# Residual linear layer with two per-example LoRA adapters, by seven-product block multiplication

A Trainium2 kernel in raw Bass, and a series of changes to it. Each change is traced through the code, then its result is given.

The kernel runs 224 steps: four groups of two batches, seven block products per group, eight output row blocks per product. SP loads weights and activations, the vector engine forms block sums, the scalar engine copies each main operand into an F32R high half and the vector engine subtracts to get the low half, and the tensor engine multiplies the halves into four PSUM banks. Between the main matmuls it also multiplies background chunks: 32 image chunks that push the first adapter through the dense layer and the second adapter, then 64 chunks that project the activations to rank space. Some early buffers share bytes with later ones, through the `early` stack or as slices of `sums`. Ordering between the five engine programs comes from counted semaphores.

## The inputs

The reference program's inputs, by name, type and shape:

~~~text
x: float32 [8, 512, 2048]
itok_B_4_50: int32 [8]
itok_B_0_23: int32 [8]
L0_cond_A: float32 [64, 2048, 16]
L0_cond_B: float32 [64, 16, 2048]
L1_cond_W: float32 [2048, 2048]
L1_cond_b: float32 [2048]
L1_cond_lora_As: float32 [32, 2048, 16]
L1_cond_lora_Bs: float32 [32, 16, 2048]
~~~

## The kernel

This version passes the check below.

~~~python
from contextlib import ExitStack
import concourse.bass as bass
from concourse import mybir
F32 = mybir.dt.float32
F32R = mybir.dt.float32r
I32 = mybir.dt.int32
ALU = mybir.AluOpType
ACT = mybir.ActivationFunctionType
P = 128
NB = 8
T = 512
D = 2048
C = D // P
R = 16
SCALE1 = 32.0 / R
DMA = 16
GROUPS = NB // 2
PRODUCTS = 7
H = C // 2
CH = H // 2
PER_GROUP = PRODUCTS * H
STEPS = GROUPS * PER_GROUP
W_BLOCKS = [((1, 0), (0, 0)), ((0, 0), (1, 1)), ((0, 0), (0, 1)), ((0, 0), None),
            ((0, 1), (1, 1)), ((1, 1), None), ((1, 0), (1, 1))]
W_SIGN = [ALU.subtract, ALU.add, ALU.add, None, ALU.subtract, None, ALU.add]
W_IDENTITY = [-1.0, 2.0, 1.0, 1.0, -1.0, 1.0, 1.0]
COPIED = [0, 1, 4]
RELEASED = [1, 2, 3, 4, 5, 6]
SUMMED = [0, 1, 2, 4, 6]
KEPT_IN = {0: 1, 1: 1, 2: 1, 4: 1, 6: 1}
STAGED = [1, 2, 3, 5, 6]
STREAMED = [2, 3, 5, 6]
RANKED = [3, 4, 5, 6]
W_ONES, W_TWOS, W_PARTS = 3, 2, 2
X_PARTS = 6
BANKS = 4
X_LOAD_AT = (0, 1, 3, 5)
X_SUM_AT = (1, 3, 5, 6)
X_SPLIT_AT = (2, 4, 7, 7)
def split_at(p):
    return X_SPLIT_AT if p > 1 else (4, 5, 7, 7)
IMAGE = 32
ROWS_SPLIT_AT = (5, 8, 11, 14)
def where(s):
    g, rest = divmod(s, PER_GROUP)
    return (g, *divmod(rest, H))
def turn(n):
    return 2 * (n // 2) + 1 - n % 2
def background(s):
    if s >= STEPS:
        return []
    g, i, o = where(s)
    if g:
        places = (0, 2, 4, 6)
        return [IMAGE + 16 * g + 4 * i + places.index(o)] if i < 4 and o in places else []
    if 4 <= s <= 16:
        counts = (2, 3, 2, 3, 2, 3, 2, 3, 2, 3, 2, 3, 2)
        first = sum(counts[:s - 4])
        return list(range(first, first + counts[s - 4]))
    if 19 <= s <= 22:
        return [IMAGE + 2 * (s - 19), IMAGE + 2 * (s - 19) + 1]
    return [IMAGE + 8 + s - 24] if 24 <= s <= 31 else []
def chunk(z):
    return (None, z) if z < IMAGE else (turn((z - IMAGE) // 8), (z - IMAGE) % 8)
def streamed(z):
    n, k = chunk(z)
    return n is None or (k < 4) == (n % 2 == 1)
STEP_OF = {z: s for s in range(STEPS) for z in background(s)}
STREAM = {z: y for y, z in enumerate(z for z in sorted(STEP_OF) if streamed(z))}
CHUNK_OF_STREAM = {y: z for z, y in STREAM.items()}
def raw_slot(y):
    return y % 3 if y < IMAGE else y % 2
def raw_loads(y):
    return sum(raw_slot(u) == raw_slot(y) for u in range(y + 1))
def raw_before(y):
    return max((u for u in range(y) if raw_slot(u) == raw_slot(y)), default=None)
FIRST = {STEP_OF[IMAGE + 8 * turn(n)]: n for n in range(NB)}
LAST = {STEP_OF[IMAGE + 8 * turn(n) + 7]: n for n in range(NB)}
IMAGE_LAST = {STEP_OF[8 * j + 7]: j for j in range(4)}
RANK_SPLIT = {(2, 7): 3, (4, 0): 4, (5, 0): 5, (6, 0): 6}
def has_sum(s):
    g, i, o = where(s)
    return s >= 0 and i in SUMMED and g <= KEPT_IN[i]
def is_made(s):
    return s >= 0 and (has_sum(s) or where(s)[1] not in SUMMED)
def made_before(s):
    return sum(is_made(t) for t in range(s))
def loads_of_one(s):
    return s // W_ONES + (s % W_ONES > 0)
def loads_of_two(k):
    return k // W_TWOS + (k % W_TWOS > 0)
def copied_before(s):
    return sum(where(t)[1] in COPIED for t in range(s))
def released_before(s):
    return sum(where(t)[1] in RELEASED for t in range(s))
def keeps_sum(s):
    return has_sum(s) and where(s)[0] == KEPT_IN[where(s)[1]]
def sums_before(s):
    return sum(has_sum(t) for t in range(s))
SUM_STEPS = [s for s in range(STEPS) if has_sum(s)]
def kept_in_slot(s):
    return sum(keeps_sum(t) for t in range(s % W_ONES, s + 1, W_ONES))
def rank_number(g, i):
    return len(RANKED) * g + RANKED.index(i)
def staged_number(p, r):
    g, i = divmod(p, PRODUCTS)
    return CH * (len(STAGED) * g + STAGED.index(i)) + r
def loads_in_slot(p, r):
    g, i = divmod(p, PRODUCTS)
    return 2 * (len(STREAMED) * g + STREAMED.index(i)) + r // 2
def last_staged(p, r):
    q = CH * p + r - 2
    while q // CH % PRODUCTS not in STAGED:
        q -= CH
    return q
def build(nc, x, ids0, ids1, a0_down, b0, w, w_rows, bias, a1, b1, identity, mask, w_sums, images, out):
    with ExitStack() as ctx:
        def sb(name, shape, dt, stack=ctx):
            return stack.enter_context(nc.sbuf_tensor(name, shape, dt))
        def bank(name):
            return ctx.enter_context(nc.psum_tensor(name, [P, T], F32))
        def sem(name):
            return ctx.enter_context(nc.semaphore(name))
        resident = [sb(f"resident{k}", [P, H, T], F32) for k in range(2)]
        x_stage = [sb(f"x_stage{k}", [P, 2, T], F32) for k in range(2)]
        w_one = [sb(f"w_one{k}", [P, H, P], F32) for k in range(W_ONES)]
        w_two = [sb(f"w_two{k}", [P, H, P], F32) for k in range(W_TWOS)]
        w_hi = [sb(f"w_hi{k}", [P, H, P], F32R) for k in range(W_PARTS)]
        w_lo = [sb(f"w_lo{k}", [P, H, P], F32R) for k in range(W_PARTS)]
        bg_raw = [sb(f"bg_raw{k}", [P, 2, T], F32) for k in range(2)]
        bg_hi = [sb(f"bg_hi{k}", [P, 2, T], F32R) for k in range(2)]
        bg_lo = [sb(f"bg_lo{k}", [P, 2, T], F32R) for k in range(2)]
        down_raw = [sb(f"down_raw{k}", [P, C, R], F32) for k in range(2)]
        sums = [sb(f"sums{k}", [P, H, T], F32) for k in range(3)]
        x_hi = [sb(f"x_hi{k}", [P, 2, T], F32R) for k in range(4)]
        x_lo = [sb(f"x_lo{k}", [P, 2, T], F32R) for k in range(4)]
        with ExitStack() as early:
            a1_raw = sb("a1_raw", [P, NB, C, R], F32, early)
            a0_raw = sb("a0_raw", [P, NB, C, R], F32, early)
            a0_hi = sb("a0_hi", [P, C, NB, R], F32R, early)
            a0_lo = sb("a0_lo", [P, C, NB, R], F32R, early)
            across_hi, across_lo = (sb(f"across_{k}", [P, P], F32R, early) for k in ("hi", "lo"))
            sb("before_image", [P, 2 * P], F32, early)
            image = sb("image", [P, T], F32, early)
            rows_hi, rows_lo = (sb(f"rows_{k}", [P, T], F32R, early) for k in ("hi", "lo"))
        for k in (4, 5):
            x_hi.append(sb(f"x_hi{k}", [P, 2, T], F32R))
            x_lo.append(sb(f"x_lo{k}", [P, 2, T], F32R))
        down = sb("down", [P, C, 4, 2, R], F32R)
        rank_raw = sb("rank_raw", [96, D // 2], F32)
        rank_w = sb("rank_w", [96, D // 2], F32R)
        rank_x = [sb(f"rank_x{k}", [96, T], F32R) for k in range(2)]
        rank_sum = sb("rank_sum", [2 * R, T], F32)
        sb("after_images", [P, 4 * P], F32)
        identity_sb = sb("identity_sb", [P, P], F32R)
        bias_sb = sb("bias_sb", [P, C], F32)
        ids_sb = sb("ids_sb", [1, 2, NB], I32)
        mask_sb = sums[1][:, 0, 0:P]
        across = sums[1][:, 1, 0:P]
        b1_rows = sums[1][:, H - 1, :]
        bg_raw.append(sums[0][:, H - 2:H, :])
        a1_cols = sums[1][:, CH - 1:H - 1, :].rearrange("p o t -> p (o t)")
        acc = [bank(f"acc{k}") for k in range(BANKS)]
        down_ps = bank("down_ps")
        image_ps = [bank(f"image_ps{k}") for k in range(2)]
        ids_loaded = sem("ids_loaded")
        bias_loaded = sem("bias_loaded")
        a0_loaded = sem("a0_loaded")
        a1_loaded = sem("a1_loaded")
        mask_loaded = sem("mask_loaded")
        b1_rows_loaded = sem("b1_rows_loaded")
        identity_loaded = sem("identity_loaded")
        a1_ready = sem("a1_ready")
        across_done = sem("across_done")
        across_made = sem("across_made")
        across_ready = sem("across_ready")
        a0_hi_ready = sem("a0_hi_ready")
        a0_ready = sem("a0_ready")
        across_hi_ready = sem("across_hi_ready")
        rows_hi_ready = sem("rows_hi_ready")
        rows_ready = sem("rows_ready")
        b1_rows_used = sem("b1_rows_used")
        image_ready = sem("image_ready")
        image_stored = sem("image_stored")
        first_loaded = [sem(f"first_loaded{h}") for h in range(2)]
        first_summed = sem("first_summed")
        first_hi_ready = sem("first_hi_ready")
        first_ready = sem("first_ready")
        w_one_loaded = [sem(f"w_one_loaded{k}") for k in range(W_ONES)]
        w_two_loaded = [sem(f"w_two_loaded{k}") for k in range(W_TWOS)]
        w_summed = sem("w_summed")
        w_made = sem("w_made")
        w_kept = [sem(f"w_kept{k}") for k in range(W_ONES)]
        w_hi_ready = sem("w_hi_ready")
        w_ready = sem("w_ready")
        resident_loaded = [[sem(f"resident_loaded{k}_{r}") for r in range(CH)] for k in range(2)]
        x_loaded = [sem(f"x_loaded{k}") for k in range(2)]
        x_summed = sem("x_summed")
        x_hi_ready = sem("x_hi_ready")
        x_ready = sem("x_ready")
        x_used = sem("x_used")
        step_done = sem("step_done")
        copied = sem("copied")
        first_added = sem("first_added")
        bank_free = sem("bank_free")
        out_stored = [sem(f"out_stored{o}") for o in range(H)]
        bg_loaded = [sem(f"bg_loaded{k}") for k in range(3)]
        bg_hi_ready = sem("bg_hi_ready")
        bg_ready = sem("bg_ready")
        bg_used = sem("bg_used")
        down_loaded = sem("down_loaded")
        down_hi_ready = sem("down_hi_ready")
        down_ready = sem("down_ready")
        down_copied = sem("down_copied")
        down_added = sem("down_added")
        rank_x_hi_ready = sem("rank_x_hi_ready")
        rank_x_ready = sem("rank_x_ready")
        rank_loaded = sem("rank_loaded")
        rank_hi_ready = sem("rank_hi_ready")
        rank_ready = sem("rank_ready")
        rank_done = sem("rank_done")
        block = ctx.enter_context(nc.Block())
        def f32(ap):
            return ap.bitcast(F32)
        def x_chunk(n, k, r):
            return x[n][:, H * k + 2 * r:H * k + 2 * r + 2, :]
        def x_source(p, r):
            i = p % PRODUCTS
            if i in STAGED:
                return x_stage[r % 2][:, :, :]
            return resident[1 if i == 0 else 0][:, 2 * r:2 * r + 2, :]
        def bg_source(z):
            n, k = chunk(z)
            if streamed(z):
                return bg_raw[raw_slot(STREAM[z])][:, :, :]
            return resident[n % 2][:, 2 * (k % 4):2 * (k % 4) + 2, :]
        def rank_side(i):
            return (0 if i in (5, 6) else 1), (1 if i in (4, 5) else 0)
        @block.sync
        def _(sp):
            def load_w(s):
                g, i, o = where(s)
                one, two = W_BLOCKS[i]
                if s >= W_ONES:
                    sp.wait_ge(w_ready, s - W_ONES + 1)
                    if keeps_sum(s - W_ONES):
                        sp.wait_ge(w_kept[s % W_ONES], DMA * kept_in_slot(s - W_ONES))
                if two and not has_sum(s):
                    made = PER_GROUP * KEPT_IN[i] + s % PER_GROUP
                    sp.wait_ge(w_kept[made % W_ONES], DMA * kept_in_slot(made))
                    source = w_sums[SUMMED.index(i), o]
                else:
                    source = w[H * one[1] + o][:, H * one[0]:H * (one[0] + 1), :]
                sp.dma_start(w_one[s % W_ONES][:, :, :], source).then_inc(w_one_loaded[s % W_ONES], DMA)
                if has_sum(s):
                    k = sums_before(s)
                    if k >= W_TWOS:
                        sp.wait_ge(w_summed, k - W_TWOS + 1)
                    sp.dma_start(w_two[k % W_TWOS][:, :, :], w[H * two[1] + o][:, H * two[0]:H * (two[0] + 1), :])\
                      .then_inc(w_two_loaded[k % W_TWOS], DMA)
            def keep_sum(s):
                if keeps_sum(s):
                    sp.wait_ge(w_made, made_before(s) + 1)
                    sp.dma_start(w_sums[SUMMED.index(where(s)[1]), where(s)[2]], w_one[s % W_ONES][:, :, :])\
                      .then_inc(w_kept[s % W_ONES], DMA)
            def load_resident(g, k, r):
                if g:
                    sp.wait_ge(x_summed, staged_number(PRODUCTS * (g - 1) + 5 + k, r) + 1)
                sp.dma_start(resident[k][:, 2 * r:2 * r + 2, :], x_chunk(2 * g + k, k, r))\
                  .then_inc(resident_loaded[k][r], DMA)
            def load_x(p, r):
                g, i = divmod(p, PRODUCTS)
                if i not in STREAMED:
                    return
                sp.wait_ge(x_ready, last_staged(p, r) + 1)
                source = x_chunk(2 * g + 1, 0, r) if i < 4 else x_chunk(2 * g, 1, r)
                sp.dma_start(x_stage[r % 2][:, :, :], source).then_inc(x_loaded[r % 2], DMA)
            def load_bg(z):
                if not streamed(z):
                    return
                y = STREAM[z]
                if raw_before(y) is not None:
                    sp.wait_ge(bg_ready, CHUNK_OF_STREAM[raw_before(y)] + 1)
                n, k = chunk(z)
                source = w_rows[k // 8][:, 2 * (k % 8):2 * (k % 8) + 2, :] if n is None \
                    else x_chunk(n, 1 - n % 2, k % 4)
                k = raw_slot(y)
                sp.dma_start(bg_raw[k][:, :, :], source).then_inc(bg_loaded[k], DMA)
            def store(s):
                g, i, o = where(s)
                if i not in RANKED:
                    return
                side, half = rank_side(i)
                k = rank_number(g, i)
                sp.wait_ge(bank_free, released_before(s) + 1)
                if k:
                    sp.wait_ge(out_stored[o], DMA * k)
                sp.dma_start(out[C * (2 * g + side) + H * half + o], sums[(2, 1, 2, 0)[i - 3]][:, o, :])\
                  .then_inc(out_stored[o], DMA)
            def adapter(n, table):
                a = sp.value_load(ids_sb[0:1, 1, n:n + 1], min_val=0, max_val=table.shape[0] - 1)
                return table[bass.ds(a, 1)]
            for h in range(2):
                half = slice(CH * h, CH * (h + 1))
                for tile, (k, q) in zip((w_one[0], w_two[0]), W_BLOCKS[0]):
                    sp.dma_start(tile[:, half, :], w[H * q][:, H * k:H * (k + 1), :][:, half, :])\
                      .then_inc(first_loaded[h], DMA)
                load_resident(0, 1, h)
            for r in (2, 3):
                load_resident(0, 1, r)
            load_w(1)
            load_w(2)
            for r in range(2):
                load_resident(0, 0, r)
            for s in range(STEPS):
                g, i, o = where(s)
                p = PRODUCTS * g + i
                keep_sum(s + 1)
                if o in X_LOAD_AT and p + 1 < PRODUCTS * GROUPS:
                    load_x(p + 1, X_LOAD_AT.index(o))
                if s + W_ONES < STEPS:
                    load_w(s + W_ONES)
                if s == 0:
                    for r in (2, 3):
                        load_resident(0, 0, r)
                    sp.wait_ge(ids_loaded, 2 * DMA)
                if s in (0, 1):
                    for n in range(4 * s, 4 * s + 4):
                        sp.dma_start(a1_raw[:, n, :, :], adapter(n, a1).rearrange("u p c r -> (u p) c r"))\
                          .then_inc(a1_loaded, DMA)
                if s == 3:
                    sp.dma_start(mask_sb, mask).then_inc(mask_loaded, DMA)
                    sp.dma_start(bias_sb[:, :], bias).then_inc(bias_loaded, DMA)
                if g + 1 < GROUPS and i == 5 and o < CH:
                    load_resident(g + 1, 0, o)
                if g + 1 < GROUPS and i == 6 and o < 2:
                    load_resident(g + 1, 1, 2 * o)
                    load_resident(g + 1, 1, 2 * o + 1)
                if s >= 2:
                    store(s - 2)
                for z in background(s + 2):
                    if s + 2 < PER_GROUP:
                        load_bg(z)
                for z in background(s + 3):
                    if s + 3 >= PER_GROUP:
                        load_bg(z)
            for s in (STEPS - 2, STEPS - 1):
                store(s)
            for o in range(H):
                sp.wait_ge(out_stored[o], DMA * 4 * GROUPS)
        @block.gpsimd
        def _(pool):
            def adapter(layer, n, table):
                a = pool.value_load(ids_sb[0:1, layer, n:n + 1], min_val=0, max_val=table.shape[0] - 1)
                return table[bass.ds(a, 1)]
            def load_down(n):
                if turn(n):
                    pool.wait_ge(down_ready, turn(n))
                pool.dma_start(down_raw[0][:, :, :], adapter(0, n, b0).rearrange("u p c r -> (u p) c r"))\
                    .then_inc(down_loaded, DMA)
                pool.dma_start(down_raw[1][:, :, :], adapter(1, n, a1).rearrange("u p c r -> (u p) c r"))\
                    .then_inc(down_loaded, DMA)
            def load_rank(g, i):
                side, half = rank_side(i)
                n, cols = 2 * g + side, slice(D // 2 * half, D // 2 * (half + 1))
                if rank_number(g, i):
                    pool.wait_ge(rank_ready, rank_number(g, i))
                pool.wait_ge(image_stored, DMA * 4)
                up = adapter(1, n, b1).rearrange("u r d -> (u r) d")[:, cols]
                for row in range(0, 96, 2 * R):
                    pool.dma_start(rank_raw[row:row + R, :], images[R * n:R * (n + 1), cols])\
                        .then_inc(rank_loaded, DMA)
                    pool.dma_start(rank_raw[row + R:row + 2 * R, :], up).then_inc(rank_loaded, DMA)
            def load_rows(j):
                cols = slice(T * j, T * (j + 1))
                if j:
                    pool.wait_ge(rows_ready, j)
                for n in range(NB):
                    pool.dma_start(b1_rows[R * n:R * (n + 1), :], adapter(1, n, b1).rearrange("u r d -> (u r) d")[:, cols])\
                        .then_inc(b1_rows_loaded, DMA)
            def keep_image(j):
                pool.wait_ge(image_ready, j + 1)
                pool.dma_start(images[:, T * j:T * (j + 1)], image[:, :]).then_inc(image_stored, DMA)
            pool.dma_start(identity_sb[:, :], identity).then_inc(identity_loaded, DMA)
            pool.dma_start(ids_sb[:, 0, :], ids0).then_inc(ids_loaded, DMA)
            pool.dma_start(ids_sb[:, 1, :], ids1).then_inc(ids_loaded, DMA)
            pool.wait_ge(ids_loaded, 2 * DMA)
            for n in range(NB):
                pool.dma_start(a0_raw[:, n, :, :], adapter(0, n, a0_down).rearrange("u p c r -> (u p) c r"))\
                    .then_inc(a0_loaded, DMA)
            for j in range(4):
                load_rows(j)
                if j:
                    keep_image(j - 1)
            for s in range(STEPS):
                g, i, o = where(s)
                if s + 4 in FIRST:
                    load_down(FIRST[s + 4])
                if s - 1 in IMAGE_LAST and IMAGE_LAST[s - 1] == 3:
                    keep_image(3)
                if i + 1 in RANKED and o == 3:
                    load_rank(g, i + 1)
        @block.tensor
        def _(pe):
            def multiply_chunk(z):
                pe.wait_ge(bg_ready, z + 1)
                n, k = chunk(z)
                hi, lo = bg_hi[z % 2], bg_lo[z % 2]
                if n is None:
                    j, k = divmod(k, 8)
                    ps = image_ps[j % 2]
                    if k == 0 and j >= 2:
                        pe.wait_ge(image_ready, j - 1)
                    if z == 0:
                        pe.wait_ge(a0_ready, 1)
                    for u in range(2):
                        c = 2 * k + u
                        wa = [t[:, c, :, :].rearrange("p n r -> p (n r)") for t in (a0_hi, a0_lo)]
                        pe.matmul(ps[:, :], wa[0], hi[:, u, :], start=(c == 0), stop=False)
                        pe.matmul(ps[:, :], wa[1], hi[:, u, :], start=False, stop=False)
                        if c // BANKS == j:
                            part = ps[:, P * (c % BANKS):P * (c % BANKS + 1)]
                            pe.matmul(part, wa[0], identity_sb[:, :], start=False, stop=False)
                            pe.matmul(part, wa[1], identity_sb[:, :], start=False, stop=False)
                        mm = pe.matmul(ps[:, :], wa[0], lo[:, u, :], start=False, stop=(c == C - 1))
                    mm.then_inc(bg_used, 1)
                    if k == (4 if j else 6):
                        pe.wait_ge(across_ready, 1)
                        pe.wait_ge(rows_ready, j + 1)
                        hi, lo = across_hi[:, :], across_lo[:, :]
                        pe.matmul(ps[:, :], hi, rows_hi[:, :], start=False, stop=False)
                        pe.matmul(ps[:, :], lo, rows_hi[:, :], start=False, stop=False)
                        pe.matmul(ps[:, :], hi, rows_lo[:, :], start=False, stop=False).then_inc(b1_rows_used, 1)
                    return
                if k == 0:
                    pe.wait_ge(down_ready, turn(n) + 1)
                    if turn(n):
                        pe.wait_ge(down_added, turn(n))
                for u in range(2):
                    c = 2 * k + u
                    weights = down[:, c, :, :, :].rearrange("p h l r -> p (h l r)")
                    pe.matmul(down_ps[:, :], weights, hi[:, u, :], start=(c == 0), stop=False)
                    mm = pe.matmul(down_ps[:, :], weights, lo[:, u, :], start=False, stop=(c == C - 1))
                mm.then_inc(bg_used, 1)
            def add_rank(s):
                g, i, o = where(s)
                if i not in RANKED:
                    return
                side, half = rank_side(i)
                if o == 0:
                    pe.wait_ge(rank_ready, rank_number(g, i) + 1)
                    pe.wait_ge(rank_x_ready, turn(2 * g + side) + 1)
                if i == 4:
                    pe.wait_ge(copied, copied_before(s) + 1)
                elif i != 6:
                    pe.wait_ge(first_added, 16 * g + 8 * (i // 5) + o + 1)
                pe.matmul(acc[s % BANKS][:, :], rank_w[:, P * o:P * (o + 1)], rank_x[side][:, :],
                          start=False, stop=True, skip_group_check=True).then_inc(rank_done, 1)
            def step(s):
                g, i, o = where(s)
                p = PRODUCTS * g + i
                ps, ws = acc[s % BANKS], s % W_PARTS
                zs = background(s)
                if s >= BANKS:
                    before = where(s - BANKS)[1]
                    if before in (0, 1):
                        pe.wait_ge(copied, copied_before(s - BANKS) + 1)
                    elif before in RELEASED:
                        pe.wait_ge(bank_free, released_before(s - BANKS) + 1)
                if s:
                    pe.wait_ge(w_ready, s + 1)
                else:
                    pe.wait_ge(first_ready, 1)
                for c in range(H):
                    if s == 0 and c == CH:
                        pe.wait_ge(w_ready, 1)
                    q = CH * p + c // 2
                    if o == 0 and c % 2 == 0:
                        pe.wait_ge(x_ready, q + 1)
                    hi, lo = x_hi[q % X_PARTS][:, c % 2, :], x_lo[q % X_PARTS][:, c % 2, :]
                    pe.matmul(ps[:, :], w_hi[ws][:, c, :], hi, start=(c == 0), stop=False)
                    pe.matmul(ps[:, :], w_hi[ws][:, c, :], lo, start=False, stop=False)
                    mm = pe.matmul(ps[:, :], w_lo[ws][:, c, :], hi, start=False, stop=(c == H - 1))
                    if o == H - 1 and c in (1, 3):
                        mm.then_inc(x_used, 1)
                    if c == H - 1:
                        mm.then_inc(step_done, 1)
                    if c == 1 and len(zs) > 0:
                        multiply_chunk(zs[0])
                    if c == 3 and s >= 1:
                        add_rank(s - 1)
                    if c == 5 and len(zs) > 1:
                        multiply_chunk(zs[1])
                    if c == 6 and len(zs) > 2:
                        multiply_chunk(zs[2])
            for s in range(5):
                step(s)
            pe.wait_ge(a0_loaded, NB * DMA)
            pe.wait_ge(a1_ready, 1)
            for c in range(C):
                mm = pe.matmul(down_ps[:, 0:P], a1_cols[:, P * c:P * (c + 1)], a0_raw[:, :, c, :], start=(c == 0), stop=(c == C - 1))
            mm.then_inc(across_done, 1)
            for s in range(5, STEPS):
                step(s)
            add_rank(STEPS - 1)
        @block.scalar
        def _(act):
            def split_w(s):
                g, i, o = where(s)
                if is_made(s):
                    act.wait_ge(w_made, made_before(s) + 1)
                else:
                    act.wait_ge(w_one_loaded[s % W_ONES], DMA * loads_of_one(s))
                if s >= W_PARTS:
                    act.wait_ge(step_done, s - W_PARTS + 1)
                act.activation(w_hi[s % W_PARTS][:, :, :], w_one[s % W_ONES][:, :, :], ACT.Copy).then_inc(w_hi_ready, 1)
            def split_x(p, r):
                i, q = p % PRODUCTS, CH * p + r
                if i in STAGED:
                    act.wait_ge(x_summed, staged_number(p, r) + 1)
                else:
                    act.wait_ge(resident_loaded[1 if i == 0 else 0][r], DMA * (p // PRODUCTS + 1))
                if q >= X_PARTS:
                    before, part = divmod(q - X_PARTS, CH)
                    if part < 2:
                        act.wait_ge(x_used, 2 * before + part + 1)
                    else:
                        act.wait_ge(step_done, H * (before + 1))
                if q == 4:
                    act.wait_ge(a1_ready, 1)
                if q == 5:
                    act.wait_ge(across_done, 1)
                    act.wait_ge(a0_ready, 1)
                act.activation(x_hi[q % X_PARTS][:, :, :], x_source(p, r), ACT.Copy).then_inc(x_hi_ready, 1)
            def copy(s):
                g, i, o = where(s)
                if i not in COPIED:
                    return
                if i == 1:
                    act.wait_ge(bank_free, released_before(s) + 1)
                else:
                    act.wait_ge(step_done, s + 1)
                stored = 4 * g + (-1, -2, None, None, 1)[i]
                if stored > 0:
                    act.wait_ge(out_stored[o], DMA * stored)
                act.activation(sums[1 if i == 1 else 2][:, o, :], acc[s % BANKS][:, :], ACT.Copy).then_inc(copied, 1)
            def split_bg(z):
                n, k = chunk(z)
                if streamed(z):
                    y = STREAM[z]
                    act.wait_ge(bg_loaded[raw_slot(y)], DMA * raw_loads(y))
                else:
                    act.wait_ge(resident_loaded[n % 2][k % 4], DMA * (n // 2 + 1))
                if z >= 2:
                    act.wait_ge(bg_used, z - 1)
                act.activation(bg_hi[z % 2][:, :, :], bg_source(z), ACT.Copy).then_inc(bg_hi_ready, 1)
            def split_down(n):
                act.wait_ge(down_loaded, 2 * DMA * (turn(n) + 1))
                if turn(n):
                    act.wait_ge(down_added, turn(n))
                else:
                    act.wait_ge(bg_used, IMAGE)
                act.activation(down[:, :, 0, 0, :], down_raw[0][:, :, :], ACT.Copy)
                act.activation(down[:, :, 0, 1, :], down_raw[1][:, :, :], ACT.Copy, scale=SCALE1).then_inc(down_hi_ready, 1)
            def copy_down(n):
                act.wait_ge(bg_used, IMAGE + 8 * (turn(n) + 1))
                if turn(n) == 0:
                    act.wait_ge(image_stored, 4 * DMA)
                else:
                    act.wait_ge(rank_x_ready, turn(n))
                act.activation(rank_sum[:, :], down_ps[2 * R:4 * R, :], ACT.Copy).then_inc(down_copied, 1)
            def split_rank_x(n):
                act.wait_ge(down_added, turn(n) + 1)
                if n >= 2:
                    act.wait_ge(rank_done, 32 * (n // 2) - (0 if n % 2 == 0 else 16))
                act.activation(rank_x[n % 2][0:2 * R, :], rank_sum[:, :], ACT.Copy)
                act.activation(rank_x[n % 2][2 * R:4 * R, :], rank_sum[:, :], ACT.Copy).then_inc(rank_x_hi_ready, 1)
            def split_rank(g, i):
                m = rank_number(g, i)
                act.wait_ge(rank_loaded, 6 * DMA * (m + 1))
                if m:
                    act.wait_ge(rank_done, H * m)
                act.activation(rank_w[:, :], rank_raw[:, :], ACT.Copy).then_inc(rank_hi_ready, 1)
            act.wait_ge(w_made, 1)
            act.activation(w_hi[0][:, 0:CH, :], w_one[0][:, 0:CH, :], ACT.Copy).then_inc(first_hi_ready, 1)
            split_x(0, 0)
            act.wait_ge(w_summed, 1)
            act.activation(w_hi[0][:, CH:H, :], w_one[0][:, CH:H, :], ACT.Copy).then_inc(w_hi_ready, 1)
            for r in range(1, CH):
                split_x(0, r)
            split_w(1)
            for s in range(STEPS):
                g, i, o = where(s)
                p = PRODUCTS * g + i
                if s >= 1 and where(s - 1)[1] != 1:
                    copy(s - 1)
                if 1 <= s < STEPS - 1:
                    split_w(s + 1)
                if s >= 1 and where(s - 1)[1] == 1:
                    copy(s - 1)
                if s == 2:
                    act.wait_ge(a0_loaded, NB * DMA)
                    act.activation(a0_hi[:, :, :, :], a0_raw[:, :, :, :].rearrange("p n c r -> p c n r"), ACT.Copy)\
                       .then_inc(a0_hi_ready, 1)
                if s == 3:
                    act.wait_ge(a1_loaded, NB * DMA)
                    act.activation(a1_cols.rearrange("p (c n r) -> p c n r", c=C, n=NB),
                                   a1_raw[:, :, :, :].rearrange("p n c r -> p c n r"), ACT.Copy).then_inc(a1_ready, 1)
                if o in split_at(p + 1)[:2] and p + 1 < PRODUCTS * GROUPS:
                    split_x(p + 1, split_at(p + 1).index(o))
                if s - 1 in LAST:
                    copy_down(LAST[s - 1])
                if s + 1 in FIRST:
                    split_down(FIRST[s + 1])
                if s:
                    for z in background(s + 1):
                        split_bg(z)
                if s in ROWS_SPLIT_AT:
                    j = ROWS_SPLIT_AT.index(s)
                    act.wait_ge(b1_rows_loaded, NB * DMA * (j + 1))
                    if j:
                        act.wait_ge(b1_rows_used, j)
                    act.activation(rows_hi[:, :], b1_rows, ACT.Copy).then_inc(rows_hi_ready, 1)
                if s - 1 in LAST:
                    split_rank_x(LAST[s - 1])
                if (i, o) in RANK_SPLIT:
                    split_rank(g, RANK_SPLIT[i, o])
                if o == X_SPLIT_AT[2] and p + 1 < PRODUCTS * GROUPS:
                    split_x(p + 1, 2)
                    split_x(p + 1, 3)
        @block.vector
        def _(dve):
            def make_w(s):
                if s >= STEPS or not is_made(s):
                    return
                g, i, o = where(s)
                one = w_one[s % W_ONES]
                dve.wait_ge(w_one_loaded[s % W_ONES], DMA * loads_of_one(s))
                if has_sum(s):
                    k = sums_before(s)
                    dve.wait_ge(w_two_loaded[k % W_TWOS], DMA * loads_of_two(k))
                    dve.tensor_tensor(one[:, :, :], one[:, :, :], w_two[k % W_TWOS][:, :, :], W_SIGN[i])\
                       .then_inc(w_summed, 1)
                    dve.wait_ge(w_summed, k + 1)
                dve.scalar_tensor_tensor(out=one[:, o, :], in0=f32(identity_sb[:, :]), scalar=W_IDENTITY[i],
                                         in1=one[:, o, :], op0=ALU.mult, op1=ALU.add).then_inc(w_made, 1)
            def split_w(s):
                dve.wait_ge(w_hi_ready, s + 1)
                dve.tensor_tensor(w_lo[s % W_PARTS][:, :, :], w_one[s % W_ONES][:, :, :],
                                  f32(w_hi[s % W_PARTS][:, :, :]), ALU.subtract).then_inc(w_ready, 1)
            def sum_x(p, r):
                g, i = divmod(p, PRODUCTS)
                if i not in STAGED:
                    return
                stage, cs = x_stage[r % 2][:, :, :], slice(2 * r, 2 * r + 2)
                if i == 1:
                    for k in range(2):
                        dve.wait_ge(resident_loaded[k][r], DMA * (g + 1))
                    if last_staged(p, r) >= 0:
                        dve.wait_ge(x_ready, last_staged(p, r) + 1)
                    dve.tensor_tensor(stage, resident[0][:, cs, :], resident[1][:, cs, :], ALU.add).then_inc(x_summed, 1)
                    return
                dve.wait_ge(x_loaded[r % 2], DMA * (loads_in_slot(p, r) + 1))
                dve.tensor_tensor(stage, stage, resident[1 if i in (3, 6) else 0][:, cs, :],
                                  ALU.subtract if i in (2, 6) else ALU.add).then_inc(x_summed, 1)
            def split_x(p, r):
                q = CH * p + r
                dve.wait_ge(x_hi_ready, q + 1)
                dve.tensor_tensor(x_lo[q % X_PARTS][:, :, :], x_source(p, r),
                                  f32(x_hi[q % X_PARTS][:, :, :]), ALU.subtract).then_inc(x_ready, 1)
            def split_bg(z):
                dve.wait_ge(bg_hi_ready, z + 1)
                dve.tensor_tensor(bg_lo[z % 2][:, :, :], bg_source(z), f32(bg_hi[z % 2][:, :, :]), ALU.subtract)\
                   .then_inc(bg_ready, 1)
            def add(s):
                g, i, o = where(s)
                ps = acc[s % BANKS][:, :]
                a0, b1, mid = (t[:, o, :] for t in sums)
                if i in (1, 2, 3, 5):
                    dve.wait_ge(step_done, s + 1)
                if i == 1:
                    dve.wait_ge(copied, copied_before(s - H) + 1)
                    if g:
                        dve.wait_ge(out_stored[o], DMA * 4 * g)
                    elif o == H - 2:
                        dve.wait_ge(bg_ready, IMAGE - 2)
                    dve.tensor_tensor(a0, mid, ps, ALU.add).then_inc(bank_free, 1)
                if i == 2:
                    dve.wait_ge(copied, copied_before(s - H) + 1)
                    dve.tensor_tensor(b1, b1, ps, ALU.add).then_inc(bank_free, 1)
                if i == 3:
                    dve.tensor_tensor(b1, b1, ps, ALU.subtract).then_inc(first_added, 1)
                if i == 5:
                    dve.wait_ge(copied, copied_before(s - H) + 1)
                    dve.tensor_tensor(a0, a0, ps, ALU.subtract).then_inc(first_added, 1)
            def complete(s):
                g, i, o = where(s)
                if i not in RANKED:
                    return
                tile, f = sums[(2, 1, 2, 0)[i - 3]][:, o, :], H * rank_side(i)[1] + o
                if rank_number(g, i) == 0 and o == 0:
                    dve.wait_ge(bias_loaded, DMA)
                dve.wait_ge(rank_done, H * rank_number(g, i) + o + 1)
                dve.scalar_tensor_tensor(out=tile, in0=acc[s % BANKS][:, :], scalar=bias_sb[:, f:f + 1], in1=tile,
                                         op0=ALU.add, op1=ALU.add).then_inc(bank_free, 1)
            def split_down(n):
                dve.wait_ge(down_hi_ready, turn(n) + 1)
                dve.tensor_tensor(down[:, :, 1, 0, :], down_raw[0][:, :, :], f32(down[:, :, 0, 0, :]), ALU.subtract)
                dve.scalar_tensor_tensor(out=down[:, :, 1, 1, :], in0=down_raw[1][:, :, :], scalar=SCALE1,
                                         in1=f32(down[:, :, 0, 1, :]), op0=ALU.mult, op1=ALU.subtract)\
                   .then_inc(down_ready, 1)
            def add_down(n):
                dve.wait_ge(down_copied, turn(n) + 1)
                dve.tensor_tensor(rank_sum[:, :], down_ps[0:2 * R, :], rank_sum[:, :], ALU.add).then_inc(down_added, 1)
            def split_rank_x(n):
                dve.wait_ge(rank_x_hi_ready, turn(n) + 1)
                dve.tensor_tensor(rank_x[n % 2][4 * R:6 * R, :], rank_sum[:, :], f32(rank_x[n % 2][0:2 * R, :]),
                                  ALU.subtract).then_inc(rank_x_ready, 1)
            def split_rank(g, i):
                dve.wait_ge(rank_hi_ready, rank_number(g, i) + 1)
                lo = rank_w[2 * R:4 * R, :]
                dve.tensor_tensor(lo, rank_raw[2 * R:4 * R, :], f32(lo), ALU.subtract).then_inc(rank_ready, 1)
            def sum_half(h):
                half = slice(CH * h, CH * (h + 1))
                dve.wait_ge(first_loaded[h], 2 * DMA)
                dve.tensor_tensor(w_one[0][:, half, :], w_one[0][:, half, :], w_two[0][:, half, :], W_SIGN[0])\
                   .then_inc(w_summed if h else first_summed, 1)
            def split_half(h):
                half = slice(CH * h, CH * (h + 1))
                if h:
                    dve.wait_ge(w_hi_ready, 1)
                else:
                    dve.wait_ge(first_hi_ready, 1)
                dve.tensor_tensor(w_lo[0][:, half, :], w_one[0][:, half, :], f32(w_hi[0][:, half, :]), ALU.subtract)\
                   .then_inc(w_ready if h else first_ready, 1)
            sum_half(0)
            dve.wait_ge(first_summed, 1)
            dve.wait_ge(identity_loaded, DMA)
            dve.scalar_tensor_tensor(out=w_one[0][:, 0, :], in0=f32(identity_sb[:, :]), scalar=W_IDENTITY[0],
                                     in1=w_one[0][:, 0, :], op0=ALU.mult, op1=ALU.add).then_inc(w_made, 1)
            split_half(0)
            sum_half(1)
            split_x(0, 0)
            split_half(1)
            for r in range(1, CH):
                split_x(0, r)
            make_w(1)
            split_w(1)
            make_w(2)
            for s in range(STEPS):
                g, i, o = where(s)
                p = PRODUCTS * g + i
                if o == 0 and s:
                    split_x(p, 3)
                if s >= 1:
                    add(s - 1)
                if 1 <= s < STEPS - 1:
                    split_w(s + 1)
                if p + 1 < PRODUCTS * GROUPS:
                    if o in X_SUM_AT:
                        sum_x(p + 1, X_SUM_AT.index(o))
                    if o in split_at(p + 1)[:2]:
                        split_x(p + 1, split_at(p + 1).index(o))
                if s - 1 in LAST:
                    add_down(LAST[s - 1])
                if s + 1 in FIRST:
                    split_down(FIRST[s + 1])
                if s:
                    make_w(s + 2)
                    for z in background(s + 1):
                        split_bg(z)
                if s == 2:
                    dve.wait_ge(a0_hi_ready, 1)
                    dve.tensor_tensor(a0_lo[:, :, :, :], a0_raw[:, :, :, :].rearrange("p n c r -> p c n r"),
                                      f32(a0_hi[:, :, :, :]), ALU.subtract).then_inc(a0_ready, 1)
                if s >= 1:
                    complete(s - 1)
                if s == 5:
                    dve.wait_ge(across_done, 1)
                    dve.wait_ge(mask_loaded, DMA)
                    dve.tensor_tensor(across, down_ps[:, 0:P], mask_sb, ALU.mult).then_inc(across_made, 1)
                    dve.wait_ge(across_made, 1)
                    dve.tensor_copy(across_hi[:, :], across).then_inc(across_hi_ready, 1)
                    dve.wait_ge(across_hi_ready, 1)
                    dve.tensor_tensor(across_lo[:, :], across, f32(across_hi[:, :]), ALU.subtract).then_inc(across_ready, 1)
                if s in ROWS_SPLIT_AT:
                    j = ROWS_SPLIT_AT.index(s)
                    dve.wait_ge(rows_hi_ready, j + 1)
                    dve.tensor_tensor(rows_lo[:, :], b1_rows, f32(rows_hi[:, :]), ALU.subtract).then_inc(rows_ready, 1)
                if s - 1 in IMAGE_LAST:
                    j = IMAGE_LAST[s - 1]
                    dve.wait_ge(bg_used, 8 * (j + 1))
                    if j:
                        dve.wait_ge(image_stored, DMA * j)
                    dve.tensor_copy(image[:, :], image_ps[j % 2][:, :]).then_inc(image_ready, 1)
                    if j == 3:
                        dve.memset(f32(down[:, :, 2:4, :, :]), 0.0)
                if s - 1 in LAST:
                    split_rank_x(LAST[s - 1])
                if (i, o) in RANK_SPLIT:
                    split_rank(g, RANK_SPLIT[i, o])
                if o == X_SPLIT_AT[2] and p + 1 < PRODUCTS * GROUPS:
                    split_x(p + 1, 2)
            add(STEPS - 1)
            complete(STEPS - 1)
def kernel(x, itok_B_4_50, itok_B_0_23, L0_cond_A, L0_cond_B, L1_cond_W, L1_cond_b,
           L1_cond_lora_As, L1_cond_lora_Bs):
    import numpy as np
    import concourse.bacc as bacc
    from concourse.bass_utils import run_bass_kernel_spmd
    def laid(a, shape, order):
        return np.ascontiguousarray(np.asarray(a).reshape(shape).transpose(order))
    n0, n1 = L0_cond_A.shape[0], L1_cond_lora_As.shape[0]
    arrays = {
        "x": laid(x, (NB, T, C, P), (0, 3, 2, 1)),
        "ids0": laid(itok_B_4_50, (1, NB), (0, 1)),
        "ids1": laid(itok_B_0_23, (1, NB), (0, 1)),
        "a0_down": laid(L0_cond_A, (n0, C, P, R), (0, 2, 1, 3)),
        "b0": laid(L0_cond_B, (n0, R, C, P), (0, 3, 2, 1)),
        "w": laid(L1_cond_W, (C, P, C, P), (0, 3, 2, 1)),
        "w_rows": laid(L1_cond_W, (D // T, T, C, P), (0, 3, 2, 1)),
        "bias": laid(L1_cond_b, (C, P), (1, 0)),
        "a1": laid(L1_cond_lora_As, (n1, C, P, R), (0, 2, 1, 3)),
        "b1": laid(L1_cond_lora_Bs, (n1, R, D), (0, 1, 2)),
        "identity": np.eye(P, dtype=np.float32),
        "mask": np.kron(np.eye(NB), np.full((R, R), SCALE1)).astype(np.float32),
    }
    nc = bacc.Bacc("TRN2", target_bir_lowering=False, num_devices=1, dynamic_dma_scratch_size=1024)
    aps = [nc.dram_tensor(name, a.shape, mybir.dt.from_np(a.dtype), kind="ExternalInput").ap()
           for name, a in arrays.items()]
    w_sums = nc.dram_tensor("w_sums", (len(SUMMED), H, P, H, P), F32, kind="Internal").ap()
    images = nc.dram_tensor("images", (P, D), F32, kind="Internal").ap()
    out = nc.dram_tensor("out", (NB * C, P, T), F32, kind="ExternalOutput").ap()
    build(nc, *aps, w_sums, images, out)
    got = run_bass_kernel_spmd(nc, [arrays], core_ids=[0]).results[0]["out"]
    return np.ascontiguousarray(got.reshape(NB, C, P, T).transpose(0, 3, 1, 2)).reshape(NB, T, D)
~~~

## The check

Each version is built for the chip and then run in the instruction-level simulator with its race detector on. The run must end, and the outputs must be finite and agree with the reference within bounds. A version can fail by a data race (a PSUM bank conflict among them), a semaphore race, a deadlock, NaN or inf, wrong values, a read of memory that it has not written, or a refusal by the build. The simulator fills memory that was never written with NaN and refuses most reads of bytes that still belong to an earlier tile.

## Change 1, to the kernel above

~~~diff
--- before.py
+++ after.py
@@ -40,7 +40,6 @@
 def split_at(p):
     return X_SPLIT_AT if p > 1 else (4, 5, 7, 7)
 IMAGE = 32
-ROWS_SPLIT_AT = (5, 8, 11, 14)
 def where(s):
     g, rest = divmod(s, PER_GROUP)
     return (g, *divmod(rest, H))
@@ -139,10 +138,9 @@
             a0_raw = sb("a0_raw", [P, NB, C, R], F32, early)
             a0_hi = sb("a0_hi", [P, C, NB, R], F32R, early)
             a0_lo = sb("a0_lo", [P, C, NB, R], F32R, early)
-            across_hi, across_lo = (sb(f"across_{k}", [P, P], F32R, early) for k in ("hi", "lo"))
-            sb("before_image", [P, 2 * P], F32, early)
+            b1_rows = sb("b1_rows", [P, T], F32, early)
             image = sb("image", [P, T], F32, early)
-            rows_hi, rows_lo = (sb(f"rows_{k}", [P, T], F32R, early) for k in ("hi", "lo"))
+            bg_raw.append(sb("bg_raw2", [P, 2, T], F32, early))
         for k in (4, 5):
             x_hi.append(sb(f"x_hi{k}", [P, 2, T], F32R))
             x_lo.append(sb(f"x_lo{k}", [P, 2, T], F32R))
@@ -156,9 +154,7 @@
         bias_sb = sb("bias_sb", [P, C], F32)
         ids_sb = sb("ids_sb", [1, 2, NB], I32)
         mask_sb = sums[1][:, 0, 0:P]
-        across = sums[1][:, 1, 0:P]
-        b1_rows = sums[1][:, H - 1, :]
-        bg_raw.append(sums[0][:, H - 2:H, :])
+        across = sums[1][:, H - 1, T - P:T]
         a1_cols = sums[1][:, CH - 1:H - 1, :].rearrange("p o t -> p (o t)")
         acc = [bank(f"acc{k}") for k in range(BANKS)]
         down_ps = bank("down_ps")
@@ -172,13 +168,9 @@
         identity_loaded = sem("identity_loaded")
         a1_ready = sem("a1_ready")
         across_done = sem("across_done")
-        across_made = sem("across_made")
         across_ready = sem("across_ready")
         a0_hi_ready = sem("a0_hi_ready")
         a0_ready = sem("a0_ready")
-        across_hi_ready = sem("across_hi_ready")
-        rows_hi_ready = sem("rows_hi_ready")
-        rows_ready = sem("rows_ready")
         b1_rows_used = sem("b1_rows_used")
         image_ready = sem("image_ready")
         image_stored = sem("image_stored")
@@ -374,7 +366,7 @@
             def load_rows(j):
                 cols = slice(T * j, T * (j + 1))
                 if j:
-                    pool.wait_ge(rows_ready, j)
+                    pool.wait_ge(b1_rows_used, j)
                 for n in range(NB):
                     pool.dma_start(b1_rows[R * n:R * (n + 1), :], adapter(1, n, b1).rearrange("u r d -> (u r) d")[:, cols])\
                         .then_inc(b1_rows_loaded, DMA)
@@ -426,11 +418,8 @@
                     mm.then_inc(bg_used, 1)
                     if k == (4 if j else 6):
                         pe.wait_ge(across_ready, 1)
-                        pe.wait_ge(rows_ready, j + 1)
-                        hi, lo = across_hi[:, :], across_lo[:, :]
-                        pe.matmul(ps[:, :], hi, rows_hi[:, :], start=False, stop=False)
-                        pe.matmul(ps[:, :], lo, rows_hi[:, :], start=False, stop=False)
-                        pe.matmul(ps[:, :], hi, rows_lo[:, :], start=False, stop=False).then_inc(b1_rows_used, 1)
+                        pe.wait_ge(b1_rows_loaded, NB * DMA * (j + 1))
+                        pe.matmul(ps[:, :], across, b1_rows[:, :], start=False, stop=False).then_inc(b1_rows_used, 1)
                     return
                 if k == 0:
                     pe.wait_ge(down_ready, turn(n) + 1)
@@ -592,17 +581,15 @@
             for s in range(STEPS):
                 g, i, o = where(s)
                 p = PRODUCTS * g + i
-                if s >= 1 and where(s - 1)[1] != 1:
-                    copy(s - 1)
                 if 1 <= s < STEPS - 1:
                     split_w(s + 1)
-                if s >= 1 and where(s - 1)[1] == 1:
+                if s >= 1:
                     copy(s - 1)
-                if s == 2:
+                if s == 1:
                     act.wait_ge(a0_loaded, NB * DMA)
                     act.activation(a0_hi[:, :, :, :], a0_raw[:, :, :, :].rearrange("p n c r -> p c n r"), ACT.Copy)\
                        .then_inc(a0_hi_ready, 1)
-                if s == 3:
+                if s == 2:
                     act.wait_ge(a1_loaded, NB * DMA)
                     act.activation(a1_cols.rearrange("p (c n r) -> p c n r", c=C, n=NB),
                                    a1_raw[:, :, :, :].rearrange("p n c r -> p c n r"), ACT.Copy).then_inc(a1_ready, 1)
@@ -610,19 +597,13 @@
                     split_x(p + 1, split_at(p + 1).index(o))
                 if s - 1 in LAST:
                     copy_down(LAST[s - 1])
-                if s + 1 in FIRST:
-                    split_down(FIRST[s + 1])
                 if s:
                     for z in background(s + 1):
                         split_bg(z)
-                if s in ROWS_SPLIT_AT:
-                    j = ROWS_SPLIT_AT.index(s)
-                    act.wait_ge(b1_rows_loaded, NB * DMA * (j + 1))
-                    if j:
-                        act.wait_ge(b1_rows_used, j)
-                    act.activation(rows_hi[:, :], b1_rows, ACT.Copy).then_inc(rows_hi_ready, 1)
                 if s - 1 in LAST:
                     split_rank_x(LAST[s - 1])
+                if s + 1 in FIRST:
+                    split_down(FIRST[s + 1])
                 if (i, o) in RANK_SPLIT:
                     split_rank(g, RANK_SPLIT[i, o])
                 if o == X_SPLIT_AT[2] and p + 1 < PRODUCTS * GROUPS:
@@ -682,8 +663,6 @@
                     dve.wait_ge(copied, copied_before(s - H) + 1)
                     if g:
                         dve.wait_ge(out_stored[o], DMA * 4 * g)
-                    elif o == H - 2:
-                        dve.wait_ge(bg_ready, IMAGE - 2)
                     dve.tensor_tensor(a0, mid, ps, ALU.add).then_inc(bank_free, 1)
                 if i == 2:
                     dve.wait_ge(copied, copied_before(s - H) + 1)
@@ -778,15 +757,7 @@
                 if s == 5:
                     dve.wait_ge(across_done, 1)
                     dve.wait_ge(mask_loaded, DMA)
-                    dve.tensor_tensor(across, down_ps[:, 0:P], mask_sb, ALU.mult).then_inc(across_made, 1)
-                    dve.wait_ge(across_made, 1)
-                    dve.tensor_copy(across_hi[:, :], across).then_inc(across_hi_ready, 1)
-                    dve.wait_ge(across_hi_ready, 1)
-                    dve.tensor_tensor(across_lo[:, :], across, f32(across_hi[:, :]), ALU.subtract).then_inc(across_ready, 1)
-                if s in ROWS_SPLIT_AT:
-                    j = ROWS_SPLIT_AT.index(s)
-                    dve.wait_ge(rows_hi_ready, j + 1)
-                    dve.tensor_tensor(rows_lo[:, :], b1_rows, f32(rows_hi[:, :]), ALU.subtract).then_inc(rows_ready, 1)
+                    dve.tensor_tensor(across, down_ps[:, 0:P], mask_sb, ALU.mult).then_inc(across_ready, 1)
                 if s - 1 in IMAGE_LAST:
                     j = IMAGE_LAST[s - 1]
                     dve.wait_ge(bg_used, 8 * (j + 1))
~~~

The change multiplies `across` and `b1_rows` as plain fp32 instead of split halves, moves `b1_rows` and the third `bg_raw` slot into early memory, and reorders some scalar work. Two things are to be checked: whether `across` in `sums[1][:, H - 1, T - P:T]` stays intact until its last matmul, and whether `b1_rows` and `bg_raw2` are finished with before `rank_x` and `rank_sum` take their bytes.

`across` is written once, at vector step 5, and read in image chunks 6, 12, 20 and 28. `a1_cols` ends before row `H - 1` of `sums[1]`, so the next writer there is `copy(15)`. It waits for `bank_free` 8, which `add(15)` posts after `step_done` 16. Chunk 28 runs at `c == 5` of step 15, ahead of the matmul that posts this count, and the Trainium skill's TensorE page has matmuls complete in program order. `across` stays intact.

`b1_rows` covers the 2,048 bytes of `rank_x0`, and `bg_raw2` covers `rank_sum` and `after_images`. `copy_down(1)` writes `rank_sum` first, behind `bg_used` 40. The last slot-2 chunk is 29. Its multiply waits for `bg_ready` 30, which follows both split reads, and it comes after the last `b1_rows` matmul in chunk 28. `split_rank_x` waits for `down_added`, which follows `copy_down`, so both buffers are finished with.

The moved `split_down(0)` follows `split_rank_x(1)`, which needs `down_added` 1. The vector engine posts that before asking for `down_hi_ready`, so no circle forms.

Verdict: it passes the check.

Result: the version passed the check.

## Change 2, to the kernel above

~~~diff
--- before.py
+++ after.py
@@ -40,7 +40,7 @@
 def split_at(p):
     return X_SPLIT_AT if p > 1 else (4, 5, 7, 7)
 IMAGE = 32
-ROWS_SPLIT_AT = (5, 8, 11, 14)
+ROWS_SPLIT_AT = (6, 8, 11, 14)
 def where(s):
     g, rest = divmod(s, PER_GROUP)
     return (g, *divmod(rest, H))
~~~

The change moves the first split of `b1_rows` into `rows_hi` and `rows_lo` from step 5 to step 6. Two things are to be checked: whether every `bg_used` wait in the `split_bg` calls ahead of that split can be met while the tensor engine still waits on `rows_ready`, and whether `load_rows(1)`, which waits on `rows_ready`, still fills `b1_rows` in time for the split at step 8.

At step 6 the scalar engine calls `split_bg` for `background(7)`, chunks 7, 8 and 9, before it reaches `if s in ROWS_SPLIT_AT`. The vector engine has the same order. Chunk z waits for `bg_used` z - 1, so chunk 9 needs 8, which means chunk 7 multiplied. On the tensor engine chunks 5 and 6 belong to step 6 and chunk 7 to step 7. Chunk 6 has `k == 6` with j = 0: the last matmul of its `u` loop posts the seventh `bg_used`, then the engine stops at `pe.wait_ge(rows_ready, j + 1)`.

The circle closes here. The tensor engine holds `bg_used` at 7 and waits for `rows_ready` 1. The scalar engine waits for `bg_used` 8 in `split_bg(9)`, so `rows_hi` is not written. The vector engine waits for `bg_hi_ready` 10 with 9 posted, ahead of the subtraction that would post `rows_ready`.

`load_rows(1)` waits for `rows_ready` 1 as well. The pool queue stays parked, `b1_rows` is not refilled, and step 8 is never reached. The kernel deadlocks.

Verdict: it deadlocks.

Result: the version deadlocked.

~~~text
DeadlockException: Deadlock detected!
simulate(): machine quiescent with 29 timeline(s) still parked — deadlock:
  core 0 I-11529: parked on SemWait { wait: SyncWait { sync_type: semaphore, id: 165, ant_name: Some("bg_hi_ready"), wait_mode: sem_ge_imm, wait_value: Some(10), wait_reg: None }, receive_overhead_ns: 7 }
  core 0 I-11531: parked on DeviceAcquire { device: Engine { engine: DVE, component: WAIT_STAGE }, role: OTHER, parts: DeviceParts { mask: 65535, mode: 0 } }
  core 0 I-11533: parked on DeviceAcquire { device: Engine { engine: DVE, component: WAIT_STAGE }, role: OTHER, parts: DeviceParts { mask: 65535, mode: 0 } }
  core 0 I-11535: parked on DeviceAcquire { device: Engine { engine: DVE, component: WAIT_STAGE }, role: OTHER, parts: DeviceParts { mask: 65535, mode: 0 } }
[cut]
~~~

## Change 3, on top of change 1

~~~diff
--- before.py
+++ after.py
@@ -331,10 +331,10 @@
                 if s >= 2:
                     store(s - 2)
                 for z in background(s + 2):
-                    if s + 2 < PER_GROUP:
+                    if z < IMAGE:
                         load_bg(z)
                 for z in background(s + 3):
-                    if s + 3 >= PER_GROUP:
+                    if z >= IMAGE:
                         load_bg(z)
             for s in (STEPS - 2, STEPS - 1):
                 store(s)
@@ -366,24 +366,23 @@
             def load_rows(j):
                 cols = slice(T * j, T * (j + 1))
                 if j:
-                    pool.wait_ge(b1_rows_used, j)
+                    keep_image(j - 1)
+                    pool.wait_ge(image_stored, DMA * j)
                 for n in range(NB):
                     pool.dma_start(b1_rows[R * n:R * (n + 1), :], adapter(1, n, b1).rearrange("u r d -> (u r) d")[:, cols])\
                         .then_inc(b1_rows_loaded, DMA)
             def keep_image(j):
                 pool.wait_ge(image_ready, j + 1)
                 pool.dma_start(images[:, T * j:T * (j + 1)], image[:, :]).then_inc(image_stored, DMA)
-            pool.dma_start(identity_sb[:, :], identity).then_inc(identity_loaded, DMA)
             pool.dma_start(ids_sb[:, 0, :], ids0).then_inc(ids_loaded, DMA)
             pool.dma_start(ids_sb[:, 1, :], ids1).then_inc(ids_loaded, DMA)
+            pool.dma_start(identity_sb[:, :], identity).then_inc(identity_loaded, DMA)
             pool.wait_ge(ids_loaded, 2 * DMA)
             for n in range(NB):
                 pool.dma_start(a0_raw[:, n, :, :], adapter(0, n, a0_down).rearrange("u p c r -> (u p) c r"))\
                     .then_inc(a0_loaded, DMA)
             for j in range(4):
                 load_rows(j)
-                if j:
-                    keep_image(j - 1)
             for s in range(STEPS):
                 g, i, o = where(s)
                 if s + 4 in FIRST:
@@ -581,15 +580,17 @@
             for s in range(STEPS):
                 g, i, o = where(s)
                 p = PRODUCTS * g + i
+                if s >= 1 and where(s - 1)[1] != 1:
+                    copy(s - 1)
                 if 1 <= s < STEPS - 1:
                     split_w(s + 1)
-                if s >= 1:
+                if s >= 1 and where(s - 1)[1] == 1:
                     copy(s - 1)
-                if s == 1:
+                if s == 2:
                     act.wait_ge(a0_loaded, NB * DMA)
                     act.activation(a0_hi[:, :, :, :], a0_raw[:, :, :, :].rearrange("p n c r -> p c n r"), ACT.Copy)\
                        .then_inc(a0_hi_ready, 1)
-                if s == 2:
+                if s == 3:
                     act.wait_ge(a1_loaded, NB * DMA)
                     act.activation(a1_cols.rearrange("p (c n r) -> p c n r", c=C, n=NB),
                                    a1_raw[:, :, :, :].rearrange("p n c r -> p c n r"), ACT.Copy).then_inc(a1_ready, 1)
@@ -597,13 +598,13 @@
                     split_x(p + 1, split_at(p + 1).index(o))
                 if s - 1 in LAST:
                     copy_down(LAST[s - 1])
+                if s + 1 in FIRST:
+                    split_down(FIRST[s + 1])
                 if s:
                     for z in background(s + 1):
                         split_bg(z)
                 if s - 1 in LAST:
                     split_rank_x(LAST[s - 1])
-                if s + 1 in FIRST:
-                    split_down(FIRST[s + 1])
                 if (i, o) in RANK_SPLIT:
                     split_rank(g, RANK_SPLIT[i, o])
                 if o == X_SPLIT_AT[2] and p + 1 < PRODUCTS * GROUPS:
~~~

The change loads every streamed non-image background chunk three steps ahead, makes `load_rows` keep the previous image and wait for `image_stored`, and reorders some scalar work. Two things are to be checked: whether `load_rows` overwrites `b1_rows` only after its matmul and without a circular wait through `image_ready`, and whether each earlier `load_bg` can get its `bg_ready` count without needing later `sp` loads.

`load_rows(j)` now waits for `image_ready` j through `keep_image(j - 1)`. That count follows `bg_used` 8j, hence chunk 8j - 1, issued after the earlier panel's `b1_rows` matmul in chunk 6, 12 or 20. The Trainium skill's TensorE page has matmuls complete in program order, so the overwrite comes later. For j = 1, chunk 12 waits for `b1_rows_loaded` 256, while `image_ready` 1 stands behind `split_bg(14)`, which needs `bg_used` 13. Chunk 12 posts its 13th count before that wait. For j = 2 and 3 the splits ahead need no chunk past 19 and 27. No circle exists.

Chunks 32 and 33, loaded at `sp` step 16, need `bg_ready` 31 and 32, from vector step 15. Chunks 34 and 35, at `sp` step 17, need 33 and 34, from vector step 18. That step's `make_w(20)` uses `load_w(20)`, issued earlier in the same `sp` iteration. Chunks 46 and 47 need 45 and 46, from vector steps 27 and 28, whose weights `sp` loaded at steps 26 and 27. Every needed load precedes its wait.

Verdict: it passes the check.

Result: the version passed the check.

## Change 4, on top of change 1

~~~diff
--- before.py
+++ after.py
@@ -27,7 +27,7 @@
 COPIED = [0, 1, 4]
 RELEASED = [1, 2, 3, 4, 5, 6]
 SUMMED = [0, 1, 2, 4, 6]
-KEPT_IN = {0: 1, 1: 1, 2: 1, 4: 1, 6: 1}
+KEPT_IN = {0: 1, 1: 1, 2: 1, 4: 0, 6: 0}
 STAGED = [1, 2, 3, 5, 6]
 STREAMED = [2, 3, 5, 6]
 RANKED = [3, 4, 5, 6]
@@ -35,7 +35,7 @@
 X_PARTS = 6
 BANKS = 4
 X_LOAD_AT = (0, 1, 3, 5)
-X_SUM_AT = (1, 3, 5, 6)
+X_SUM_AT = (2, 4, 5, 6)
 X_SPLIT_AT = (2, 4, 7, 7)
 def split_at(p):
     return X_SPLIT_AT if p > 1 else (4, 5, 7, 7)
@@ -50,10 +50,10 @@
         return []
     g, i, o = where(s)
     if g:
-        places = (0, 2, 4, 6)
+        places = (0, 2, 4, 5)
         return [IMAGE + 16 * g + 4 * i + places.index(o)] if i < 4 and o in places else []
     if 4 <= s <= 16:
-        counts = (2, 3, 2, 3, 2, 3, 2, 3, 2, 3, 2, 3, 2)
+        counts = (2, 2, 2, 3, 2, 3, 2, 3, 2, 3, 3, 2, 3)
         first = sum(counts[:s - 4])
         return list(range(first, first + counts[s - 4]))
     if 19 <= s <= 22:
@@ -581,15 +581,17 @@
             for s in range(STEPS):
                 g, i, o = where(s)
                 p = PRODUCTS * g + i
+                if s >= 1 and where(s - 1)[1] != 1:
+                    copy(s - 1)
                 if 1 <= s < STEPS - 1:
                     split_w(s + 1)
-                if s >= 1:
+                if s >= 1 and where(s - 1)[1] == 1:
                     copy(s - 1)
-                if s == 1:
+                if s == 2:
                     act.wait_ge(a0_loaded, NB * DMA)
                     act.activation(a0_hi[:, :, :, :], a0_raw[:, :, :, :].rearrange("p n c r -> p c n r"), ACT.Copy)\
                        .then_inc(a0_hi_ready, 1)
-                if s == 2:
+                if s == 3:
                     act.wait_ge(a1_loaded, NB * DMA)
                     act.activation(a1_cols.rearrange("p (c n r) -> p c n r", c=C, n=NB),
                                    a1_raw[:, :, :, :].rearrange("p n c r -> p c n r"), ACT.Copy).then_inc(a1_ready, 1)
@@ -597,13 +599,13 @@
                     split_x(p + 1, split_at(p + 1).index(o))
                 if s - 1 in LAST:
                     copy_down(LAST[s - 1])
+                if s + 1 in FIRST:
+                    split_down(FIRST[s + 1])
                 if s:
                     for z in background(s + 1):
                         split_bg(z)
                 if s - 1 in LAST:
                     split_rank_x(LAST[s - 1])
-                if s + 1 in FIRST:
-                    split_down(FIRST[s + 1])
                 if (i, o) in RANK_SPLIT:
                     split_rank(g, RANK_SPLIT[i, o])
                 if o == X_SPLIT_AT[2] and p + 1 < PRODUCTS * GROUPS:
~~~

The change keeps the weight sums of products 4 and 6 in group 0, shifts the x sums and background chunks, and reorders some scalar work. Two things are to be checked: whether `w_kept`, `made_before` and the `w_sums` reads agree on which sums exist in each group, and whether each `split_bg` under the new `counts` can get its `bg_used` count without a circular wait.

`has_sum` and `keeps_sum` hold for products 4 and 6 in group 0 only, steps 32 to 39 and 48 to 55. `keep_sum` stores each after `w_made`, posted once the identity is in. From group 1 `is_made` is false, so `make_w` returns, `made_before` skips those steps, and the scalar `split_w` waits for `w_one_loaded`. `load_w(88)` gets `made` = 32 and waits for `w_kept[2]` at 16. For `made` = 39, steps 33, 36 and 39 used slot 0, so it waits for 48. All three agree.

`split_bg(z)` needs chunk z - 2. In a three-chunk step, such as chunks 6 to 8 in step 7, the last split needs that step's first chunk, multiplied at `c == 1` with splits already issued. In a two-chunk step it needs the previous step's last chunk. Each chunk posts `bg_used` before its `b1_rows_loaded` wait. Those rows follow the matmuls of chunks 6, 12 and 20 and images copied at vector steps 8 and 11. Chunk 24 needs `image_ready` 2, also from vector step 11. No wait turns back on itself.

Verdict: it passes the check.

Result: the version passed the check.

## Change 5, to the kernel above

~~~diff
--- before.py
+++ after.py
@@ -682,8 +682,6 @@
                     dve.wait_ge(copied, copied_before(s - H) + 1)
                     if g:
                         dve.wait_ge(out_stored[o], DMA * 4 * g)
-                    elif o == H - 2:
-                        dve.wait_ge(bg_ready, IMAGE - 2)
                     dve.tensor_tensor(a0, mid, ps, ALU.add).then_inc(bank_free, 1)
                 if i == 2:
                     dve.wait_ge(copied, copied_before(s - H) + 1)
~~~

The change removes the wait on `bg_ready` that stood before `add` writes `sums[0][:, H - 2, :]` in group 0, memory shared with `bg_raw[2]`. Two things are to be checked: whether the vector engine's last `split_bg` read of `bg_raw[2]` is ordered before that write, and whether the remaining waits order the scalar engine's reads and the DMA loads of `bg_raw[2]` before it.

`bg_raw[2]` is `sums[0][:, H - 2:H, :]`, and its last chunk is 29, since 29 % 3 = 2. The vector engine reads it in `split_bg(29)` at step 14; `add(14)` writes row `H - 2` at step 15. `add(14)` waits for `step_done` 15 and `copied` 7. Step 14 carries chunks 25 and 26, so it covers `bg_ready` 27. The furthest earlier wait is `bg_hi_ready` 30: the scalar engine posts it after `bg_used` 28, chunk 27, which waited for `bg_ready` 28. The read in `split_bg(29)` posts the 30th count, and nothing ahead of the write waits for it.

The other accesses are ordered. `split_bg(29)` itself waits for `bg_hi_ready` 30, so the scalar read is over, and that read waited for `bg_loaded[2]` at 160, so all ten loads have landed.

The vector engine's own read therefore races with its write. On a chip two Vector instructions stand between them in a strict FIFO queue, but the race detector demands a semaphore path.

Verdict: it fails with a data race.

Result: the version failed with a data race.

~~~text
RaceCondition: Single-core race (core 0)
WRITE(sums0) without proper synchronization with prior op READ(sums0) which is DVE instruction #115, but this WRITE is only synchronized with DVE instructions through #113.
Prior Instruction I-11670 : DVE TensorTensor wait:S[bg_hi_ready]>=30 out=[dt.float32r@bg_lo1_set:[[1024, 128], [1, 1024]]] in=[dt.float32@sums0_set+3072:[[4096, 128], [1, 1024]], dt.float32@bg_hi1_set:[[1024, 128], [1, 1024]]] op=AluOpType.subtract  update:S[bg_ready]++1
Current Instruction I-11678 : DVE TensorTensor wait:S[copied]>=7 out=[dt.float32@sums0_set+3072:[[4096, 128], [1, 512]]] in=[dt.float32@sums2_set+3072:[[4096, 128], [1, 512]], dt.float32@acc2_set:[[512, 128], [1, 512]]] op=AluOpType.add  update:S[bank_free]++1
~~~
